# A change to a kernel

A Trainium2 kernel in raw Bass. Each change is traced through the code before it is run; then its result is given, and at the end why.

## The kernel

This version passes the check below. Parts that the changes do not touch are left out, as marked.

~~~python
from contextlib import ExitStack
import concourse.bass as bass
from concourse import mybir
F32 = mybir.dt.float32
F32R = mybir.dt.float32r
I32 = mybir.dt.int32
ACT = mybir.ActivationFunctionType
ALU = mybir.AluOpType
P = 128
LORA_SCALE = 0.5
class Tile:
    def __init__(self, pair, offset):
        self.pair, self.offset = pair, offset
        self.parity = offset % 2
    def __add__(self, n):
        return Tile(self.pair, self.offset + n)
    def __sub__(self, n):
        return Tile(self.pair, self.offset - n)
    def times(self, k, plus=0):
        return self.pair * (2 * k) + (k * self.offset + plus)
    def of_parity(self, k):
        return self.pair * k + k * (self.offset // 2 + 1)
def build(nc, x_rows, x_cols, w_gu, w_down, a_all, b_all, w_mix, idx_lora, idx_mix, out):
    TILES, _, H = x_rows.shape
    HC = H // P
    F = w_gu.shape[3]
    SAMPLES = 4
    ROWS = P // SAMPLES
    RANK = b_all.shape[1]
    SR = SAMPLES * RANK
    NS = 3
    SW = (SR + F) // NS
    starts = [max(0, SW * j - SR) for j in range(NS)]
    widths = [SW * (j + 1) - SR - starts[j] for j in range(NS)]
    assert NS * SW == SR + F and SW % 2 == 0 and SW <= 512
    FC = -(-F // P)
    chunk_rows = [min(P, F - P * k) for k in range(FC)]
    batches = [range(0, starts[1] // P), range(starts[1] // P, starts[2] // P), range(starts[2] // P, FC)]
    BATCH = max(len(b) for b in batches)
    AGU = HC * 2 * RANK
    AD = FC * RANK
    BD0 = 2 * F
    BROW = 2 * F + H
    STAGE = 2 * H
    HH = H // 2
    assert 2 * SR == P and 2 * max(widths) <= STAGE and HH + SR <= 512
    with ExitStack() as ctx:
        def sb(name, shape, dt=F32):
            return ctx.enter_context(nc.sbuf_tensor(name, shape, dt))
        def bank(name):
            return ctx.enter_context(nc.psum_tensor(name, [P, 512], F32))
        def sem(name):
            return ctx.enter_context(nc.semaphore(name))
        wgu_hi = sb("wgu_hi", [P, 2, HC, SR + F], F32R)
        wgu_lo = sb("wgu_lo", [P, 2, HC, SR + F], F32R)
        wd_hi = sb("wd_hi", [P, FC, H + SR], F32R)
        wd_lo = sb("wd_lo", [P, FC, H + SR], F32R)
        stage = sb("stage", [P, 2, STAGE])
        a_raw = sb("a_raw", [P, 2, SAMPLES, AGU + AD])
        b_raw = sb("b_raw", [P, BROW])
        b_gu = sb("b_gu", [P, 2, F], F32R)
# ... lines 62 to 68 left out
        xr = sb("xr", [P, 2, H])
        h_hi = sb("h_hi", [P, H], F32R)
        h_lo = sb("h_lo", [P, H], F32R)
        act_sb = sb("act_sb", [P, F])
# ... lines 73 to 79 left out
        tdt_lo = sb("tdt_lo", [P, P], F32R)
        own = sb("own", [P, SR])
        ident = sb("ident", [P, P])
        idx = sb("idx", [1, 2, idx_lora.shape[0]], I32)
        gu_ps = [bank(f"gu_ps{n}") for n in range(3)]
        d_banks = ctx.enter_context(nc.psum_tensor("d_banks", [P, 2, 512], F32))
        d_ps = d_banks[:, :, 0:HH]
# ... lines 87 to 89 left out
        t_bank = bank("t_bank")
        tt_ps = t_bank[:, 0:2 * P].rearrange("p (g n) -> p g n", g=2)
        tdt_ps = t_bank[:, 2 * P:3 * P]
        idx_ld = sem("idx_ld")
        w_ld = [sem(f"w_ld{n}") for n in range(3)]
        xt_ld = sem("xt_ld")
        a_ld = [sem(f"a_ld{n}") for n in range(2)]
        b_ld = [sem(f"b_ld{n}") for n in range(2)]
# ... lines 98 to 104 left out
        mix_zero = sem("mix_zero")
        w_hi_done = sem("w_hi_done")
        w_done = sem("w_done")
        xt_hi_done = sem("xt_hi_done")
        xt_done = sem("xt_done")
        agu_hi_done = sem("agu_hi_done")
        agu_done = sem("agu_done")
# ... lines 112 to 142 left out
        pieces = []
        for j in range(NS):
            for g in range(2):
                for c in range(0, HC, 2):
                    fs = slice(starts[j], starts[j] + widths[j])
                    ws = slice(SR + starts[j], SR + starts[j] + widths[j])
                    pieces.append((wgu_hi[:, g, c:c + 2, ws], wgu_lo[:, g, c:c + 2, ws],
                                   w_gu[g, c:c + 2, :, fs].rearrange("c p f -> p c f"), P, 2, widths[j]))
        GU_PIECES = len(pieces)
        for k in range(0, FC, 2):
            n = min(2, FC - k)
            r = chunk_rows[k] if n == 1 else P
            pieces.append((wd_hi[0:r, k:k + n, 0:H], wd_lo[0:r, k:k + n, 0:H],
                           w_down[k:k + n, 0:r, :].rearrange("c p f -> p c f"), r, n, H))
        def slot(n):
            _, _, _, r, c, w = pieces[n]
            flat = xr[:, :, :].rearrange("p a f -> p (a f)") if n % 3 == 2 else stage[:, n % 3, :]
            return flat[0:r, 0:c * w].rearrange("p (c f) -> p c f", c=c)
        def piece_of(g, j, c):
            return (j * 2 + g) * (HC // 2) + c // 2
        def b_half(tile):
            return (slice(0, SR), slice(SR, P)) if tile.parity == 0 else (slice(SR, P), slice(0, SR))
        def gu_cols(j):
            return slice(starts[j], starts[j] + widths[j])
        def gu_out(j, g):
            return gu_ps[(2 * j + g) % 3][:, SW - widths[j]:SW]
        def a_gu_to(w):
            return w[:, :, :, 0:SR].rearrange("p g c (s r) -> p s (g c) r", s=SAMPLES)
        def a_gu_from(tile):
            return a_raw[:, tile.parity, :, 0:AGU].rearrange("p s (n r) -> p s n r", r=RANK)
        def a_down_to(w):
            return w[:, :, H:].rearrange("p k (s r) -> p s k r", s=SAMPLES)
        def a_down_from(tile):
            return a_raw[:, tile.parity, :, AGU:].rearrange("p s (k r) -> p s k r", r=RANK)
        block = ctx.enter_context(nc.Block())
        @block.sync
        def _(sp):
            def load_xt(tile, first=False):
                at = sp.snap(tile.times(1))
                if not first:
                    sp.wait_ge(xt_done, tile.times(1))
                sp.dma_start(xt_raw[:], x_cols[bass.ds(at, 1)].rearrange("a p c n -> p (a c) n")
                             ).then_inc(xt_ld, 16)
            def load_a(tile, first=False):
                which = [sp.value_load(idx[0:1, 0, bass.ds(tile.times(SAMPLES, s), 1)], min_val=0,
                                       max_val=a_all.shape[0] - 1) for s in range(SAMPLES)]
                if not first:
                    sp.wait_ge(ad_done, tile.times(1, -1))
                for s in range(SAMPLES):
                    sp.dma_start(a_raw[:, tile.parity, s, :],
                                 a_all[bass.ds(which[s], 1)].rearrange("a p n -> (a p) n")
                                 ).then_inc(a_ld[tile.parity], 16)
            def load_b(tile, first=False):
                which = [sp.value_load(idx[0:1, 0, bass.ds(tile.times(SAMPLES, s), 1)], min_val=0,
                                       max_val=b_all.shape[0] - 1) for s in range(SAMPLES)]
                if not first:
                    sp.wait_ge(bd_done, tile.times(1, -1))
                for s in range(SAMPLES):
                    at = SR * tile.parity + RANK * s
                    sp.dma_start(b_raw[at:at + RANK, :],
                                 b_all[bass.ds(which[s], 1)].rearrange("a r n -> (a r) n")
                                 ).then_inc(b_ld[tile.parity], 16)
            def load_mix(tile, first=False):
                which = [sp.value_load(idx[0:1, 1, bass.ds(tile.times(SAMPLES, s), 1)], min_val=0,
                                       max_val=w_mix.shape[0] - 1) for s in range(SAMPLES)]
                if not first:
                    sp.wait_ge(mix_done, tile.times(1))
                for s in range(SAMPLES):
                    rs = slice(ROWS * s, ROWS * (s + 1))
                    sp.dma_start(mix_raw[rs, rs], w_mix[bass.ds(which[s], 1)].rearrange("a c d -> (a c) d")
                                 ).then_inc(mix_ld, 16)
            def load_x(tile, first=False):
                at = sp.snap(tile.times(1))
                if not first:
                    sp.wait_ge(stored[tile.parity], (tile - 2).of_parity(16))
                sp.dma_start(xr[:, tile.parity, :], x_rows[bass.ds(at, 1)].rearrange("a p h -> (a p) h")
                             ).then_inc(x_ld[tile.parity], 16)
            def store(tile):
                at = sp.snap(tile.times(1))
                sp.wait_ge(out_done, tile.times(1, 1))
                sp.dma_start(out[bass.ds(at, 1)].rearrange("a p h -> (a p) h"), xr[:, tile.parity, :]
                             ).then_inc(stored[tile.parity], 16)
            def load_piece(n):
                if n >= 3:
                    sp.wait_ge(w_done, n - 2)
                sp.dma_start(slot(n), pieces[n][2]).then_inc(w_ld[n % 3], 16)
            sp.dma_start(idx[0:1, 0, :], idx_lora.rearrange("(a n) -> a n", a=1)).then_inc(idx_ld, 16)
            sp.dma_start(idx[0:1, 1, :], idx_mix.rearrange("(a n) -> a n", a=1)).then_inc(idx_ld, 16)
            t0 = Tile(0, 0)
            load_xt(t0, first=True)
            sp.wait_ge(idx_ld, 32)
            load_a(t0, first=True)
            for n in range(0, 6):
                load_piece(n)
            load_b(t0, first=True)
            for n in range(6, 8):
                load_piece(n)
            load_xt(t0 + 1)
            load_a(t0 + 1, first=True)
            for n in range(8, 12):
                load_piece(n)
            load_b(t0 + 1, first=True)
            for n in range(12, len(pieces)):
                load_piece(n)
            sp.wait_ge(mix_zero, 1)
            load_mix(t0, first=True)
            load_xt(t0 + 2)
            sp.wait_ge(w_done, len(pieces))
            load_x(t0, first=True)
            load_a(t0 + 2)
            load_b(t0 + 2)
            def step(i, more=True, head=False):
                if more:
                    load_xt(i + 2)
                load_mix(i)
                if more:
                    load_a(i + 2)
                load_x(i, first=head)
                if more:
                    load_b(i + 2)
                store(i - 1)
# ... lines 264 to 271 left out
            for tile in (last - 1, last):
                sp.wait_ge(stored[tile.parity], tile.of_parity(16))
        @block.gpsimd
        def _(pool):
            nc.gpsimd.memset(ident[:], 0.0).then_inc(zeroed, 1)
            pool.wait_ge(zeroed, 1)
            nc.gpsimd.affine_select(out=ident[:], in_=ident[:], compare_op=ALU.not_equal, fill=1.0, base=0,
                                    pattern=[[-1, P]], channel_multiplier=1).then_inc(consts, 1)
            nc.gpsimd.memset(mix_raw[:], 0.0).then_inc(mix_zero, 1)
        @block.scalar
        def _(act):
            def hi(dst, src):
                return nc.scalar.activation(dst, src, ACT.Copy)
            def weights(n):
                act.wait_ge(w_ld[n % 3], 16 * (n // 3 + 1))
                hi(pieces[n][0], slot(n)).then_inc(w_hi_done, 1)
            def xt(tile, first=False):
                act.wait_ge(xt_ld, tile.times(16, 16))
                if not first:
                    act.wait_ge(up_mm, tile.times(NS, -NS))
                hi(xt_hi[:, tile.parity], xt_raw[:]).then_inc(xt_hi_done, 1)
            def a_gu(tile, first=False):
                act.wait_ge(a_ld[tile.parity], tile.of_parity(16 * SAMPLES))
                if not first:
                    act.wait_ge(t_mm, tile.times(1))
                hi(a_gu_to(wgu_hi), a_gu_from(tile)).then_inc(agu_hi_done, 1)
            def a_down(tile, first=False):
                act.wait_ge(a_ld[tile.parity], tile.of_parity(16 * SAMPLES))
                if not first:
                    act.wait_ge(dn_mm, tile.times(NS))
                hi(a_down_to(wd_hi), a_down_from(tile)).then_inc(ad_hi_done, 1)
            def b_slice(tile, j, first=False):
                half, _ = b_half(tile)
                act.wait_ge(b_ld[tile.parity], tile.of_parity(16 * SAMPLES))
                if not first:
                    act.wait_ge(up_mm, tile.times(NS, j + 1 - NS))
                hi(b_gu[half, :, gu_cols(j)],
                   b_raw[half, 0:2 * F].rearrange("p (g f) -> p g f", g=2)[:, :, gu_cols(j)]
                   ).then_inc(b_hi_done, 1)
            def b_down(tile, first=False):
                half, _ = b_half(tile)
                act.wait_ge(b_ld[tile.parity], tile.of_parity(16 * SAMPLES))
                if not first:
                    act.wait_ge(d_mm, tile.times(1))
                hi(b_dn[half, :], b_raw[half, BD0:]).then_inc(bd_hi_done, 1)
            def mix(tile, first=False):
                act.wait_ge(mix_ld, tile.times(16 * SAMPLES, 16 * SAMPLES))
                if not first:
                    act.wait_ge(mix_mm, tile.times(1))
                hi(mix_hi[:], mix_raw[:]).then_inc(mix_hi_done, 1)
            def silu(tile, j, first=False):
                q = tile.times(NS, j)
                act.wait_ge(gate_mm, q + 1)
                if not first:
                    act.wait_ge(at_mm, tile.times(NS, -1 if j == 0 else 0))
                nc.scalar.activation(act_sb[:, gu_cols(j)], gu_out(j, 0), ACT.Silu).then_inc(silu_done, 1)
            def act_t(tile, b, first=False):
                s = (tile.parity * NS + b) % 2
                act.wait_ge(at_mm, tile.times(NS, b + 1))
                if not (first and b < 2):
                    act.wait_ge(dn_mm, tile.times(NS, b - 1))
                n = len(batches[b])
                full = n if chunk_rows[batches[b][-1]] == P else n - 1
                last = hi(at_hi[:, s, 0:full, :], tr_ps[:, 0:full * P].rearrange("p (c n) -> p c n", n=P))
                if full < n:
                    r = chunk_rows[-1]
                    last = hi(at_hi[0:r, s, full, :], tr_ps[0:r, full * P:n * P])
                last.then_inc(at_hi_done, 1)
            def t_t(tile):
                act.wait_ge(tt_mm, tile.times(1, 1))
                hi(tt_hi[:], tt_ps).then_inc(tt_hi_done, 1)
            def td_t(tile, first=False):
                act.wait_ge(tdt_mm, tile.times(1, 1))
                if not first:
                    act.wait_ge(d_mm, tile.times(1))
                hi(tdt_hi[:], tdt_ps).then_inc(tdt_hi_done, 1)
            def h_part(tile, first=False):
                act.wait_ge(h_done, tile.times(1, 1))
                if not first:
                    act.wait_ge(mix_mm, tile.times(1))
                hi(h_hi[:], xr[:, tile.parity, :]).then_inc(h_hi_done, 1)
            def step(i, prev=True, nxt=True, head=False, second=False):
                if nxt:
                    xt(i + 1, first=head)
                if prev:
                    mix(i - 1, first=second)
                    act_t(i - 1, 2)
                t_t(i)
                if nxt:
                    a_gu(i + 1)
                silu(i, 0, first=head)
                silu(i, 1, first=head)
                if head:
                    for n in range(8, GU_PIECES):
                        weights(n)
                if nxt:
                    b_slice(i + 1, 0)
                act_t(i, 0, first=head)
                if head:
                    for n in range(GU_PIECES, GU_PIECES + 2):
                        weights(n)
                a_down(i, first=head)
                if nxt:
                    b_slice(i + 1, 1)
                if prev:
                    td_t(i - 1, first=second)
                if head:
                    for n in range(GU_PIECES + 2, GU_PIECES + 4):
                        weights(n)
                silu(i, 2, first=head)
                act_t(i, 1, first=head)
                if head:
                    for n in range(GU_PIECES + 4, len(pieces)):
                        weights(n)
                if prev:
                    h_part(i - 1, first=second)
                if nxt:
                    b_slice(i + 1, 2)
                b_down(i, first=head)
            t0 = Tile(0, 0)
            xt(t0, first=True)
            a_gu(t0, first=True)
            for n in range(0, 6):
                weights(n)
            for j in range(NS):
                b_slice(t0, j, first=True)
            for n in range(6, 8):
                weights(n)
            step(t0, prev=False, head=True)
            step(t0 + 1, second=True)
            with act.Fori(1, (TILES - 2) // 2) as pair:
                step(Tile(pair, 0))
# ... lines 404 to 412 left out
        def _(dve):
            def lo(dst, src, his):
                return nc.vector.tensor_tensor(dst, src, his.bitcast(F32), ALU.subtract)
            def weights(n):
                dve.wait_ge(w_hi_done, n + 1)
                lo(pieces[n][1], slot(n), pieces[n][0]).then_inc(w_done, 1)
            def xt(tile):
                dve.wait_ge(xt_hi_done, tile.times(1, 1))
                lo(xt_lo[:, tile.parity], xt_raw[:], xt_hi[:, tile.parity]).then_inc(xt_done, 1)
            def a_gu(tile):
                dve.wait_ge(agu_hi_done, tile.times(1, 1))
                lo(a_gu_to(wgu_lo), a_gu_from(tile), a_gu_to(wgu_hi)).then_inc(agu_done, 1)
            def a_down(tile):
                dve.wait_ge(ad_hi_done, tile.times(1, 1))
                lo(a_down_to(wd_lo), a_down_from(tile), a_down_to(wd_hi)).then_inc(ad_done, 1)
            def b_slice(tile, j):
                half, other = b_half(tile)
                dve.wait_ge(b_hi_done, tile.times(NS, j + 1))
                lo(b_gu[other, :, gu_cols(j)],
                   b_raw[half, 0:2 * F].rearrange("p (g f) -> p g f", g=2)[:, :, gu_cols(j)],
                   b_gu[half, :, gu_cols(j)]).then_inc(b_done, 1)
            def b_down(tile):
                half, other = b_half(tile)
                dve.wait_ge(bd_hi_done, tile.times(1, 1))
                lo(b_dn[other, :], b_raw[half, BD0:], b_dn[half, :]).then_inc(bd_done, 1)
            def mix(tile):
                dve.wait_ge(mix_hi_done, tile.times(1, 1))
                lo(mix_lo[:], mix_raw[:], mix_hi[:]).then_inc(mix_done, 1)
            def mul(tile, j):
                dve.wait_ge(silu_done, tile.times(NS, j + 1))
                dve.wait_ge(up_mm, tile.times(NS, j + 1))
                s = act_sb[:, gu_cols(j)]
                nc.vector.tensor_tensor(s, gu_out(j, 1), s, ALU.mult).then_inc(mul_done, 1)
            def act_t(tile, b):
                s = (tile.parity * NS + b) % 2
                dve.wait_ge(at_hi_done, tile.times(NS, b + 1))
                n = len(batches[b])
                full = n if chunk_rows[batches[b][-1]] == P else n - 1
                last = lo(at_lo[:, s, 0:full, :], tr_ps[:, 0:full * P].rearrange("p (c n) -> p c n", n=P),
                          at_hi[:, s, 0:full, :])
                if full < n:
                    r = chunk_rows[-1]
                    last = lo(at_lo[0:r, s, full, :], tr_ps[0:r, full * P:n * P], at_hi[0:r, s, full, :])
                last.then_inc(at_done, 1)
            def t_mask(tile, first=False):
                dve.wait_ge(t_mm, tile.times(1, 1))
                if not first:
                    dve.wait_ge(tt_mm, tile.times(1))
                for g in range(2):
                    for d in range(2):
                        last = nc.vector.tensor_tensor(t_own[:, g, d, :], gu_ps[g][:, 0:SR], own[:], ALU.mult)
                last.then_inc(t_done, 1)
            def td_mask(tile, first=False):
                dve.wait_ge(dn_mm, tile.times(NS, NS))
                if not first:
                    dve.wait_ge(tdt_mm, tile.times(1))
                for d in range(2):
                    last = nc.vector.tensor_tensor(td_own[:, d, :], td_ps, own[:], ALU.mult)
                last.then_inc(td_done, 1)
            def t_t(tile):
                dve.wait_ge(tt_hi_done, tile.times(1, 1))
                lo(tt_lo[:], tt_ps, tt_hi[:]).then_inc(tt_done, 1)
            def td_t(tile):
                dve.wait_ge(tdt_hi_done, tile.times(1, 1))
                lo(tdt_lo[:], tdt_ps, tdt_hi[:]).then_inc(tdt_done, 1)
            def h_sum(tile):
                dve.wait_ge(d_mm, tile.times(1, 1))
                dve.wait_ge(x_ld[tile.parity], tile.of_parity(16))
                rows = xr[:, tile.parity, :].rearrange("p (a n) -> p a n", a=2)
                nc.vector.tensor_tensor(rows, d_ps, rows, ALU.add).then_inc(h_done, 1)
            def h_part(tile):
                dve.wait_ge(h_hi_done, tile.times(1, 1))
                lo(h_lo[:], xr[:, tile.parity, :], h_hi[:]).then_inc(h_split, 1)
            def out_sum(tile):
                dve.wait_ge(mix_mm, tile.times(1, 1))
                nc.vector.tensor_tensor(xr[:, tile.parity, :], mix_ps, xr[:, tile.parity, :],
                                        ALU.add).then_inc(out_done, 1)
            def step(i, prev=True, nxt=True, head=False, second=False):
                if nxt:
                    xt(i + 1)
                if prev:
                    mix(i - 1)
                    act_t(i - 1, 2)
                t_mask(i, first=head)
                t_t(i)
                if nxt:
                    a_gu(i + 1)
                if prev:
                    td_mask(i - 1, first=second)
                mul(i, 0)
                if head:
                    for n in range(8, GU_PIECES):
                        weights(n)
                if nxt:
                    b_slice(i + 1, 0)
                mul(i, 1)
                act_t(i, 0)
                if head:
                    for n in range(GU_PIECES, GU_PIECES + 2):
                        weights(n)
                a_down(i)
                if nxt:
                    b_slice(i + 1, 1)
                if prev:
                    td_t(i - 1)
                if head:
                    for n in range(GU_PIECES + 2, GU_PIECES + 4):
                        weights(n)
                if prev:
                    h_sum(i - 1)
                act_t(i, 1)
                if head:
                    for n in range(GU_PIECES + 4, len(pieces)):
                        weights(n)
                if prev:
                    h_part(i - 1)
                mul(i, 2)
                if nxt:
                    b_slice(i + 1, 2)
                b_down(i)
                if prev:
                    out_sum(i - 1)
            nc.vector.memset(own[:], 0.0).then_inc(own_zero, 1)
            dve.wait_ge(own_zero, 1)
            for s in range(SAMPLES):
                nc.vector.memset(own[ROWS * s:ROWS * (s + 1), RANK * s:RANK * (s + 1)], LORA_SCALE
                                 ).then_inc(own_set, 1)
            dve.wait_ge(own_set, SAMPLES)
            t0 = Tile(0, 0)
            xt(t0)
            a_gu(t0)
            for n in range(0, 6):
                weights(n)
            for j in range(NS):
                b_slice(t0, j)
            for n in range(6, 8):
                weights(n)
            step(t0, prev=False, head=True)
            step(t0 + 1, second=True)
            with dve.Fori(1, (TILES - 2) // 2) as pair:
                step(Tile(pair, 0))
# ... lines 554 to 565 left out
        def _(pe):
            def t_transpose(tile, first=False):
                pe.wait_ge(t_done, tile.times(1, 1))
                if not first:
                    pe.wait_ge(tt_done, tile.times(1))
                for g in range(2):
                    last = nc.tensor.transpose(tt_ps[:, g, :], t_own[:, g].rearrange("p d n -> p (d n)"),
                                               ident[:])
                last.then_inc(tt_mm, 1)
            def dense(tile, j, g, head=False):
                if j == 0 and g == 0:
                    pe.wait_ge(xt_done, tile.times(1, 1))
                    pe.wait_ge(agu_done, tile.times(1, 1))
                if g == 0:
                    if not (head and j < 2):
                        pe.wait_ge(mul_done, tile.times(NS, j - 1))
                elif not (head and j == 0):
                    pe.wait_ge(silu_done, tile.times(NS, j))
                ps = gu_ps[(2 * j + g) % 3][:, 0:SW]
                p = tile.parity
                for c in range(HC):
                    if head and c % 2 == 0:
                        pe.wait_ge(w_done, piece_of(g, j, c) + 1)
                    w_hi, w_lo = (w[:, g, c, SW * j:SW * (j + 1)] for w in (wgu_hi, wgu_lo))
                    nc.tensor.matmul(ps, xt_hi[:, p, c, :], w_hi, start=(c == 0), stop=False)
                    nc.tensor.matmul(ps, xt_hi[:, p, c, :], w_lo, start=False, stop=False)
# ... lines 592 to 595 left out
            def adapt(tile, j, g):
                if g == 0:
                    if j == 0:
                        pe.wait_ge(tt_done, tile.times(1, 1))
                    pe.wait_ge(b_done, tile.times(NS, j + 1))
                ps = gu_out(j, g)
                nc.tensor.matmul(ps, tt_hi[:, g, :], b_gu[:, g, gu_cols(j)], start=False, stop=False,
                                 skip_group_check=(j == 0))
                nc.tensor.matmul(ps, tt_lo[:, g, :], b_gu[:, g, gu_cols(j)], start=False, stop=True,
                                 skip_group_check=(j == 0)).then_inc(up_mm if g else gate_mm, 1)
            def act_transpose(tile, b, head=False):
                pe.wait_ge(mul_done, tile.times(NS, b + 1))
                if not (head and b == 0):
                    pe.wait_ge(at_done, tile.times(NS, b))
                for n, k in enumerate(batches[b]):
                    r = chunk_rows[k]
                    last = nc.tensor.transpose(tr_ps[0:r, P * n:P * (n + 1)], act_sb[:, P * k:P * k + r],
                                               ident[:])
                last.then_inc(at_mm, 1)
            def down(tile, b, head=False):
                s = (tile.parity * NS + b) % 2
                pe.wait_ge(at_done, tile.times(NS, b + 1))
                if b == 0:
                    pe.wait_ge(ad_done, tile.times(1, 1))
                    if not head:
                        pe.wait_ge(h_done, tile.times(1))
                for n, k in enumerate(batches[b]):
                    if head:
                        pe.wait_ge(w_done, GU_PIECES + k // 2 + 1)
                    r = chunk_rows[k]
                    for t, (a, w) in enumerate(((at_hi, wd_hi), (at_hi, wd_lo), (at_lo, wd_hi))):
                        for half, cols in enumerate((slice(0, HH), slice(HH, H + SR))):
# ... lines 628 to 631 left out
            def td_transpose(tile):
                pe.wait_ge(td_done, tile.times(1, 1))
                nc.tensor.transpose(tdt_ps, td_own[:].rearrange("p d n -> p (d n)"), ident[:]
                                    ).then_inc(tdt_mm, 1)
            def adapt_down(tile):
                pe.wait_ge(tdt_done, tile.times(1, 1))
                pe.wait_ge(bd_done, tile.times(1, 1))
                for half in range(2):
                    cols = b_dn[:, HH * half:HH * (half + 1)]
                    nc.tensor.matmul(d_ps[:, half], tdt_hi[:], cols, start=False, stop=False,
                                     skip_group_check=True)
                    last = nc.tensor.matmul(d_ps[:, half], tdt_lo[:], cols, start=False, stop=True,
                                            skip_group_check=True)
                last.then_inc(d_mm, 1)
            def mix(tile, second=False):
                pe.wait_ge(mix_done, tile.times(1, 1))
                pe.wait_ge(h_split, tile.times(1, 1))
                if not second:
                    pe.wait_ge(out_done, tile.times(1))
                nc.tensor.matmul(mix_ps, mix_hi[:], h_hi[:], start=True, stop=False)
                nc.tensor.matmul(mix_ps, mix_lo[:], h_hi[:], start=False, stop=False)
                nc.tensor.matmul(mix_ps, mix_hi[:], h_lo[:], start=False, stop=True).then_inc(mix_mm, 1)
            def step(i, prev=True, head=False, second=False):
                dense(i, 0, 0, head=head)
                dense(i, 0, 1, head=head)
                if prev:
                    act_transpose(i - 1, 2)
                dense(i, 1, 0, head=head)
                t_transpose(i, first=head)
                if prev:
                    down(i - 1, 2, head=second)
                adapt(i, 0, 0)
                adapt(i, 0, 1)
                adapt(i, 1, 0)
                dense(i, 1, 1, head=head)
                adapt(i, 1, 1)
                act_transpose(i, 0, head=head)
                dense(i, 2, 0, head=head)
                if prev:
                    td_transpose(i - 1)
                dense(i, 2, 1, head=head)
                if prev:
                    adapt_down(i - 1)
                adapt(i, 2, 0)
                adapt(i, 2, 1)
                act_transpose(i, 1, head=head)
                down(i, 0, head=head)
                if prev:
                    mix(i - 1, second=second)
                down(i, 1, head=head)
# ... lines 682 to 696 left out
def kernel(**inputs):
# ... lines 698 to 700 left out
    given = {k: np.asarray(v) for k, v in inputs.items()}
# ... lines 702 to 707 left out
    def by_partition(a):
        a = np.pad(a, ((0, 0), (0, 0), (0, -a.shape[2] % P)))
        return a.reshape(a.shape[0], a.shape[1], -1, P).transpose(0, 3, 2, 1)
# ... lines 711 to 713 left out
    a_gu = np.stack([by_partition(ag), by_partition(au)], axis=2)
# ... lines 715 to 717 left out
    arrays = {
# ... lines 719 to 722 left out
        "a_all": a_all,
        "b_all": b_all,
        "w_mix": given["L1_cond_weights"],
        "idx_lora": given["itok_B_2_6"],
        "idx_mix": given["itok_B_0_15"],
    }
    arrays = {k: np.ascontiguousarray(v) for k, v in arrays.items()}
    nc = bacc.Bacc("TRN2", target_bir_lowering=False, num_devices=1, dynamic_dma_scratch_size=1024)
    args = [nc.dram_tensor(f"in_{k}", v.shape, mybir.dt.from_np(v.dtype), kind="ExternalInput").ap()
            for k, v in arrays.items()]
    out = nc.dram_tensor("out_0", (tiles, P, hidden), F32, kind="ExternalOutput").ap()
# ... lines 734 to 737 left out
~~~

## The check

Each version is built for the chip and then run in the instruction-level simulator with its race detector on. The run must end, and the outputs must be finite and agree with the reference within bounds. A version can fail by a data race, a semaphore race, a deadlock, NaN or inf, wrong values, a read of memory that it has not written, or a refusal by the build. The simulator fills memory that was never written with NaN and refuses most reads of bytes that still belong to an earlier tile.

## Change 1, to the kernel above

~~~diff
--- before.py
+++ after.py
@@ -3,7 +3,6 @@
 from concourse import mybir
 F32 = mybir.dt.float32
 F32R = mybir.dt.float32r
-I32 = mybir.dt.int32
 ACT = mybir.ActivationFunctionType
 ALU = mybir.AluOpType
 P = 128
@@ -41,9 +40,9 @@
     AD = FC * RANK
     BD0 = 2 * F
     BROW = 2 * F + H
-    STAGE = 2 * H
+    STAGE = H
     HH = H // 2
-    assert 2 * SR == P and 2 * max(widths) <= STAGE and HH + SR <= 512
+    assert 2 * SR == P and SW <= STAGE and HH + SR <= 512 and 2 * STAGE <= min(F, SAMPLES * (AGU + AD))
     with ExitStack() as ctx:
         def sb(name, shape, dt=F32):
             return ctx.enter_context(nc.sbuf_tensor(name, shape, dt))
@@ -55,7 +54,7 @@
         wgu_lo = sb("wgu_lo", [P, 2, HC, SR + F], F32R)
         wd_hi = sb("wd_hi", [P, FC, H + SR], F32R)
         wd_lo = sb("wd_lo", [P, FC, H + SR], F32R)
-        stage = sb("stage", [P, 2, STAGE])
+        stage = sb("stage", [P, 4, STAGE])
         a_raw = sb("a_raw", [P, 2, SAMPLES, AGU + AD])
         b_raw = sb("b_raw", [P, BROW])
         b_gu = sb("b_gu", [P, 2, F], F32R)
@@ -80,7 +79,6 @@
         tdt_lo = sb("tdt_lo", [P, P], F32R)
         own = sb("own", [P, SR])
         ident = sb("ident", [P, P])
-        idx = sb("idx", [1, 2, idx_lora.shape[0]], I32)
         gu_ps = [bank(f"gu_ps{n}") for n in range(3)]
         d_banks = ctx.enter_context(nc.psum_tensor("d_banks", [P, 2, 512], F32))
         d_ps = d_banks[:, :, 0:HH]
@@ -90,8 +88,7 @@
         t_bank = bank("t_bank")
         tt_ps = t_bank[:, 0:2 * P].rearrange("p (g n) -> p g n", g=2)
         tdt_ps = t_bank[:, 2 * P:3 * P]
-        idx_ld = sem("idx_ld")
-        w_ld = [sem(f"w_ld{n}") for n in range(3)]
+        w_ld = [sem(f"w_ld{n}") for n in range(10)]
         xt_ld = sem("xt_ld")
         a_ld = [sem(f"a_ld{n}") for n in range(2)]
         b_ld = [sem(f"b_ld{n}") for n in range(2)]
@@ -105,6 +102,7 @@
         mix_zero = sem("mix_zero")
         w_hi_done = sem("w_hi_done")
         w_done = sem("w_done")
+        wd_done = sem("wd_done")
         xt_hi_done = sem("xt_hi_done")
         xt_done = sem("xt_done")
         agu_hi_done = sem("agu_hi_done")
@@ -143,23 +141,35 @@
         pieces = []
         for j in range(NS):
             for g in range(2):
-                for c in range(0, HC, 2):
+                for c in range(HC):
                     fs = slice(starts[j], starts[j] + widths[j])
                     ws = slice(SR + starts[j], SR + starts[j] + widths[j])
-                    pieces.append((wgu_hi[:, g, c:c + 2, ws], wgu_lo[:, g, c:c + 2, ws],
-                                   w_gu[g, c:c + 2, :, fs].rearrange("c p f -> p c f"), P, 2, widths[j]))
+                    pieces.append((wgu_hi[:, g, c, ws], wgu_lo[:, g, c, ws], w_gu[g, c, :, fs]))
         GU_PIECES = len(pieces)
-        for k in range(0, FC, 2):
-            n = min(2, FC - k)
-            r = chunk_rows[k] if n == 1 else P
-            pieces.append((wd_hi[0:r, k:k + n, 0:H], wd_lo[0:r, k:k + n, 0:H],
-                           w_down[k:k + n, 0:r, :].rearrange("c p f -> p c f"), r, n, H))
+        for k, n in enumerate(chunk_rows):
+            pieces.append((wd_hi[0:n, k, 0:H], wd_lo[0:n, k, 0:H], w_down[k, 0:n, :]))
+        slots = [stage[:, n, :] for n in range(4)]
+        slots += [xr[:, n, :] for n in range(2)]
+        a_flat = a_raw[:, 1].rearrange("p s n -> p (s n)")
+        slots += [buf[:, STAGE * n:STAGE * (n + 1)] for buf in (a_flat, act_sb) for n in range(2)]
+        KEPT = len(slots) - 2
+        ACT_PIECES = KEPT + 2
+        def slot_no(n):
+            return n if n < KEPT + 2 else (n - KEPT - 2) % KEPT
         def slot(n):
-            _, _, _, r, c, w = pieces[n]
-            flat = xr[:, :, :].rearrange("p a f -> p (a f)") if n % 3 == 2 else stage[:, n % 3, :]
-            return flat[0:r, 0:c * w].rearrange("p (c f) -> p c f", c=c)
+            to = pieces[n][0]
+            return slots[slot_no(n)][0:to.shape[0], 0:to.shape[1]]
+        def slot_before(n):
+            return None if n < KEPT + 2 else n - KEPT - (2 if n < 2 * KEPT + 2 else 0)
+        def slot_uses(n):
+            return sum(slot_no(m) == slot_no(n) for m in range(n + 1))
+        def piece_split(eng, n):
+            if n < GU_PIECES:
+                eng.wait_ge(w_done, n + 1)
+            else:
+                eng.wait_ge(wd_done, n - GU_PIECES + 1)
         def piece_of(g, j, c):
-            return (j * 2 + g) * (HC // 2) + c // 2
+            return (j * 2 + g) * HC + c
         def b_half(tile):
             return (slice(0, SR), slice(SR, P)) if tile.parity == 0 else (slice(SR, P), slice(0, SR))
         def gu_cols(j):
@@ -184,7 +194,7 @@
                 sp.dma_start(xt_raw[:], x_cols[bass.ds(at, 1)].rearrange("a p c n -> p (a c) n")
                              ).then_inc(xt_ld, 16)
             def load_a(tile, first=False):
-                which = [sp.value_load(idx[0:1, 0, bass.ds(tile.times(SAMPLES, s), 1)], min_val=0,
+                which = [sp.value_load(idx_lora[0:1, bass.ds(tile.times(SAMPLES, s), 1)], min_val=0,
                                        max_val=a_all.shape[0] - 1) for s in range(SAMPLES)]
                 if not first:
                     sp.wait_ge(ad_done, tile.times(1, -1))
@@ -193,7 +203,7 @@
                                  a_all[bass.ds(which[s], 1)].rearrange("a p n -> (a p) n")
                                  ).then_inc(a_ld[tile.parity], 16)
             def load_b(tile, first=False):
-                which = [sp.value_load(idx[0:1, 0, bass.ds(tile.times(SAMPLES, s), 1)], min_val=0,
+                which = [sp.value_load(idx_lora[0:1, bass.ds(tile.times(SAMPLES, s), 1)], min_val=0,
                                        max_val=b_all.shape[0] - 1) for s in range(SAMPLES)]
                 if not first:
                     sp.wait_ge(bd_done, tile.times(1, -1))
@@ -203,7 +213,7 @@
                                  b_all[bass.ds(which[s], 1)].rearrange("a r n -> (a r) n")
                                  ).then_inc(b_ld[tile.parity], 16)
             def load_mix(tile, first=False):
-                which = [sp.value_load(idx[0:1, 1, bass.ds(tile.times(SAMPLES, s), 1)], min_val=0,
+                which = [sp.value_load(idx_mix[0:1, bass.ds(tile.times(SAMPLES, s), 1)], min_val=0,
                                        max_val=w_mix.shape[0] - 1) for s in range(SAMPLES)]
                 if not first:
                     sp.wait_ge(mix_done, tile.times(1))
@@ -223,32 +233,29 @@
                 sp.dma_start(out[bass.ds(at, 1)].rearrange("a p h -> (a p) h"), xr[:, tile.parity, :]
                              ).then_inc(stored[tile.parity], 16)
             def load_piece(n):
-                if n >= 3:
-                    sp.wait_ge(w_done, n - 2)
-                sp.dma_start(slot(n), pieces[n][2]).then_inc(w_ld[n % 3], 16)
-            sp.dma_start(idx[0:1, 0, :], idx_lora.rearrange("(a n) -> a n", a=1)).then_inc(idx_ld, 16)
-            sp.dma_start(idx[0:1, 1, :], idx_mix.rearrange("(a n) -> a n", a=1)).then_inc(idx_ld, 16)
+                if slot_before(n) is not None:
+                    piece_split(sp, slot_before(n))
+                sp.dma_start(slot(n), pieces[n][2]).then_inc(w_ld[slot_no(n)], 16)
             t0 = Tile(0, 0)
             load_xt(t0, first=True)
-            sp.wait_ge(idx_ld, 32)
+            for n in range(0, 4):
+                load_piece(n)
             load_a(t0, first=True)
-            for n in range(0, 6):
+            for n in range(4, 12):
                 load_piece(n)
             load_b(t0, first=True)
-            for n in range(6, 8):
+            for n in range(12, GU_PIECES):
                 load_piece(n)
             load_xt(t0 + 1)
+            for n in range(GU_PIECES, len(pieces)):
+                load_piece(n)
+            piece_split(sp, len(pieces) - 1)
             load_a(t0 + 1, first=True)
-            for n in range(8, 12):
-                load_piece(n)
             load_b(t0 + 1, first=True)
-            for n in range(12, len(pieces)):
-                load_piece(n)
             sp.wait_ge(mix_zero, 1)
             load_mix(t0, first=True)
+            load_x(t0, first=True)
             load_xt(t0 + 2)
-            sp.wait_ge(w_done, len(pieces))
-            load_x(t0, first=True)
             load_a(t0 + 2)
             load_b(t0 + 2)
             def step(i, more=True, head=False):
@@ -278,12 +285,16 @@
             nc.gpsimd.affine_select(out=ident[:], in_=ident[:], compare_op=ALU.not_equal, fill=1.0, base=0,
                                     pattern=[[-1, P]], channel_multiplier=1).then_inc(consts, 1)
             nc.gpsimd.memset(mix_raw[:], 0.0).then_inc(mix_zero, 1)
+            for n in range(GU_PIECES, len(pieces)):
+                pool.wait_ge(w_hi_done, n + 1)
+                nc.gpsimd.tensor_tensor(pieces[n][1], slot(n), pieces[n][0].bitcast(F32), ALU.subtract
+                                        ).then_inc(wd_done, 1)
         @block.scalar
         def _(act):
             def hi(dst, src):
                 return nc.scalar.activation(dst, src, ACT.Copy)
             def weights(n):
-                act.wait_ge(w_ld[n % 3], 16 * (n // 3 + 1))
+                act.wait_ge(w_ld[slot_no(n)], 16 * slot_uses(n))
                 hi(pieces[n][0], slot(n)).then_inc(w_hi_done, 1)
             def xt(tile, first=False):
                 act.wait_ge(xt_ld, tile.times(16, 16))
@@ -322,7 +333,9 @@
             def silu(tile, j, first=False):
                 q = tile.times(NS, j)
                 act.wait_ge(gate_mm, q + 1)
-                if not first:
+                if first:
+                    act.wait_ge(w_done, ACT_PIECES)
+                else:
                     act.wait_ge(at_mm, tile.times(NS, -1 if j == 0 else 0))
                 nc.scalar.activation(act_sb[:, gu_cols(j)], gu_out(j, 0), ACT.Silu).then_inc(silu_done, 1)
             def act_t(tile, b, first=False):
@@ -350,54 +363,63 @@
                 if not first:
                     act.wait_ge(mix_mm, tile.times(1))
                 hi(h_hi[:], xr[:, tile.parity, :]).then_inc(h_hi_done, 1)
-            def step(i, prev=True, nxt=True, head=False, second=False):
-                if nxt:
-                    xt(i + 1, first=head)
-                if prev:
-                    mix(i - 1, first=second)
-                    act_t(i - 1, 2)
+            def first_step(i):
+                xt(i, first=True)
+                for n in range(0, 4):
+                    weights(n)
+                a_gu(i, first=True)
+                for n in range(4, 12):
+                    weights(n)
                 t_t(i)
+                b_slice(i, 0, first=True)
+                for n in range(12, 16):
+                    weights(n)
+                silu(i, 0, first=True)
+                silu(i, 1, first=True)
+                b_slice(i, 1, first=True)
+                for n in range(16, 20):
+                    weights(n)
+                act_t(i, 0, first=True)
+                a_down(i, first=True)
+                for n in range(20, GU_PIECES):
+                    weights(n)
+                b_slice(i, 2, first=True)
+                xt(i + 1, first=True)
+                for n in range(GU_PIECES, GU_PIECES + 6):
+                    weights(n)
+                silu(i, 2, first=True)
+                act_t(i, 1, first=True)
+                for n in range(GU_PIECES + 6, len(pieces)):
+                    weights(n)
+                a_gu(i + 1)
+                for j in range(NS):
+                    b_slice(i + 1, j)
+                b_down(i, first=True)
+            def step(i, nxt=True, second=False):
+                if nxt:
+                    xt(i + 1)
+                mix(i - 1, first=second)
+                act_t(i - 1, 2)
+                t_t(i)
                 if nxt:
                     a_gu(i + 1)
-                silu(i, 0, first=head)
-                silu(i, 1, first=head)
-                if head:
-                    for n in range(8, GU_PIECES):
-                        weights(n)
+                silu(i, 0)
+                silu(i, 1)
                 if nxt:
                     b_slice(i + 1, 0)
-                act_t(i, 0, first=head)
-                if head:
-                    for n in range(GU_PIECES, GU_PIECES + 2):
-                        weights(n)
-                a_down(i, first=head)
+                act_t(i, 0)
+                a_down(i)
                 if nxt:
                     b_slice(i + 1, 1)
-                if prev:
-                    td_t(i - 1, first=second)
-                if head:
-                    for n in range(GU_PIECES + 2, GU_PIECES + 4):
-                        weights(n)
-                silu(i, 2, first=head)
-                act_t(i, 1, first=head)
-                if head:
-                    for n in range(GU_PIECES + 4, len(pieces)):
-                        weights(n)
-                if prev:
-                    h_part(i - 1, first=second)
+                td_t(i - 1, first=second)
+                silu(i, 2)
+                act_t(i, 1)
+                h_part(i - 1, first=second)
                 if nxt:
                     b_slice(i + 1, 2)
-                b_down(i, first=head)
+                b_down(i)
             t0 = Tile(0, 0)
-            xt(t0, first=True)
-            a_gu(t0, first=True)
-            for n in range(0, 6):
-                weights(n)
-            for j in range(NS):
-                b_slice(t0, j, first=True)
-            for n in range(6, 8):
-                weights(n)
-            step(t0, prev=False, head=True)
+            first_step(t0)
             step(t0 + 1, second=True)
             with act.Fori(1, (TILES - 2) // 2) as pair:
                 step(Tile(pair, 0))
@@ -487,51 +509,62 @@
                 dve.wait_ge(mix_mm, tile.times(1, 1))
                 nc.vector.tensor_tensor(xr[:, tile.parity, :], mix_ps, xr[:, tile.parity, :],
                                         ALU.add).then_inc(out_done, 1)
-            def step(i, prev=True, nxt=True, head=False, second=False):
+            def first_step(i):
+                xt(i)
+                for n in range(0, 4):
+                    weights(n)
+                a_gu(i)
+                for n in range(4, 12):
+                    weights(n)
+                t_mask(i, first=True)
+                t_t(i)
+                b_slice(i, 0)
+                for n in range(12, 16):
+                    weights(n)
+                mul(i, 0)
+                b_slice(i, 1)
+                for n in range(16, 20):
+                    weights(n)
+                mul(i, 1)
+                act_t(i, 0)
+                a_down(i)
+                for n in range(20, GU_PIECES):
+                    weights(n)
+                b_slice(i, 2)
+                xt(i + 1)
+                act_t(i, 1)
+                mul(i, 2)
+                a_gu(i + 1)
+                for j in range(NS):
+                    b_slice(i + 1, j)
+                b_down(i)
+            def step(i, nxt=True, second=False):
                 if nxt:
                     xt(i + 1)
-                if prev:
-                    mix(i - 1)
-                    act_t(i - 1, 2)
-                t_mask(i, first=head)
+                mix(i - 1)
+                act_t(i - 1, 2)
+                t_mask(i)
                 t_t(i)
                 if nxt:
                     a_gu(i + 1)
-                if prev:
-                    td_mask(i - 1, first=second)
+                td_mask(i - 1, first=second)
                 mul(i, 0)
-                if head:
-                    for n in range(8, GU_PIECES):
-                        weights(n)
                 if nxt:
                     b_slice(i + 1, 0)
                 mul(i, 1)
                 act_t(i, 0)
-                if head:
-                    for n in range(GU_PIECES, GU_PIECES + 2):
-                        weights(n)
                 a_down(i)
                 if nxt:
                     b_slice(i + 1, 1)
-                if prev:
-                    td_t(i - 1)
-                if head:
-                    for n in range(GU_PIECES + 2, GU_PIECES + 4):
-                        weights(n)
-                if prev:
-                    h_sum(i - 1)
+                td_t(i - 1)
+                h_sum(i - 1)
                 act_t(i, 1)
-                if head:
-                    for n in range(GU_PIECES + 4, len(pieces)):
-                        weights(n)
-                if prev:
-                    h_part(i - 1)
+                h_part(i - 1)
                 mul(i, 2)
                 if nxt:
                     b_slice(i + 1, 2)
                 b_down(i)
-                if prev:
-                    out_sum(i - 1)
+                out_sum(i - 1)
             nc.vector.memset(own[:], 0.0).then_inc(own_zero, 1)
             dve.wait_ge(own_zero, 1)
             for s in range(SAMPLES):
@@ -539,15 +572,7 @@
                                  ).then_inc(own_set, 1)
             dve.wait_ge(own_set, SAMPLES)
             t0 = Tile(0, 0)
-            xt(t0)
-            a_gu(t0)
-            for n in range(0, 6):
-                weights(n)
-            for j in range(NS):
-                b_slice(t0, j)
-            for n in range(6, 8):
-                weights(n)
-            step(t0, prev=False, head=True)
+            first_step(t0)
             step(t0 + 1, second=True)
             with dve.Fori(1, (TILES - 2) // 2) as pair:
                 step(Tile(pair, 0))
@@ -584,8 +609,8 @@
                 ps = gu_ps[(2 * j + g) % 3][:, 0:SW]
                 p = tile.parity
                 for c in range(HC):
-                    if head and c % 2 == 0:
-                        pe.wait_ge(w_done, piece_of(g, j, c) + 1)
+                    if head:
+                        piece_split(pe, piece_of(g, j, c))
                     w_hi, w_lo = (w[:, g, c, SW * j:SW * (j + 1)] for w in (wgu_hi, wgu_lo))
                     nc.tensor.matmul(ps, xt_hi[:, p, c, :], w_hi, start=(c == 0), stop=False)
                     nc.tensor.matmul(ps, xt_hi[:, p, c, :], w_lo, start=False, stop=False)
@@ -621,7 +646,7 @@
                         pe.wait_ge(h_done, tile.times(1))
                 for n, k in enumerate(batches[b]):
                     if head:
-                        pe.wait_ge(w_done, GU_PIECES + k // 2 + 1)
+                        piece_split(pe, GU_PIECES + k)
                     r = chunk_rows[k]
                     for t, (a, w) in enumerate(((at_hi, wd_hi), (at_hi, wd_lo), (at_lo, wd_hi))):
                         for half, cols in enumerate((slice(0, HH), slice(HH, H + SR))):
@@ -723,8 +748,8 @@
         "a_all": a_all,
         "b_all": b_all,
         "w_mix": given["L1_cond_weights"],
-        "idx_lora": given["itok_B_2_6"],
-        "idx_mix": given["itok_B_0_15"],
+        "idx_lora": given["itok_B_2_6"][None],
+        "idx_mix": given["itok_B_0_15"][None],
     }
     arrays = {k: np.ascontiguousarray(v) for k, v in arrays.items()}
     nc = bacc.Bacc("TRN2", target_bir_lowering=False, num_devices=1, dynamic_dma_scratch_size=1024)
~~~

### Trace

1. The diff, in order.
 - `I32` and the SBUF tile `idx` go. `STAGE` becomes `H`, with a new assert; `stage` becomes four slots.
 - `idx_ld` goes, `w_ld` grows from 3 to 10 semaphores, and `wd_done` is new.
 - `pieces` hold one chunk each. `slots` also take in `xr`, `a_raw[:, 1]` and `act_sb`. `slot_no`, `slot_before`, `slot_uses` and `piece_split` are new; `piece_of` is recounted.
 - `value_load` reads `idx_lora` and `idx_mix` in DRAM, which are now `[1, n]`.
 - The sync prologue is reordered.
 - GpSimd gains a loop that splits the `w_down` pieces.
 - `silu(first=True)` waits `w_done >= ACT_PIECES`.
 - ScalarE and VectorE get a `first_step`; their `step` loses `prev` and `head`.
 - PE waits use `piece_split`; its printed step order is untouched.

2. Shapes. The literals 8 and 12 of the passing prologue, with `NS * 2 * HC / 2` pieces, fit HC = 4, so H = 512 and `GU_PIECES` is now 24. F is not printed; F = 1376 would give SW = 480, widths 416, 480, 480, FC = 11 and 35 pieces. `2 * STAGE` is 1024, below 1376 and below 4 * 304 = 1216. With these values the assert holds. SBUF changes little: `stage` stays 2048 words and `idx` leaves.

3. Does slot recycling name the right predecessor? There are ten slots and KEPT = 8. Pieces 0..9 take slots 0..9. Piece 10 takes slot 0, and `slot_before(10)` = 0. Piece 17 takes slot 7, predecessor 7. Piece 18 takes slot 0, predecessor 10. Piece 34 takes slot 0, predecessor 26, guarded by `wd_done >= 3`. `slot_uses(18)` is 3, so ACT waits 48 on `w_ld[0]`. Each slot has its own semaphore, and a refill waits for the split of the old piece, which itself waited for the load. The counts agree.

4. Can the borrowed buffers be overwritten early?
 - `act_sb` holds only pieces 8 and 9; the first silu waits `w_done >= 10`, and that VectorE count implies that both ACT reads are finished.
 - `a_raw[:, 1]` is refilled by `load_a(t0 + 1)` after `piece_split(sp, len(pieces) - 1)`, which is `wd_done >= 11`. VectorE's splits are covered too, because loading piece 31 waited `w_done >= 24`.
 - `xr` is loaded after the same wait. No early overwrite here.

5. Is the GpSimd subtract legal? Its operands `wd_lo`, `slot(n)` and `wd_hi` are all SBUF, so the Trainium skill's ban on GpSimd touching PSUM is not met. `w_hi_done >= n + 1` orders it after ACT; ACT emits 0..34 in order. Each output goes to `wd_done`, which PE `down` waits through `piece_split(pe, GU_PIECES + k)`.

6. `value_load` from DRAM: the inputs are in DRAM before the start and the index bounds are unchanged. Whether the builder takes a DRAM source is not shown, so it stays an open, minor risk.

7. Now the first tile, engine by engine. ACT runs `xt`, weights 0..3, `a_gu`, weights 4..11, then `t_t(i)`, which waits `tt_mm >= 1`. PE needs pieces 0..11 for `dense(0,0)`, `dense(0,1)` and `dense(1,0)`: `piece_of(0, 1, 3)` = 11. VectorE has split exactly 0..11 before `t_mask`. `t_mask` waits `t_mm`, whose increment lies in left-out lines of `dense`. Then `t_transpose` raises `tt_mm` to 1, ACT's `t_t` goes, and VectorE's `t_t` raises `tt_done` to 1. No stall so far.

8. Next, ACT runs `b_slice(i, 0, first=True)`: `b_ld[0] >= 64` is met, since `load_b(t0)` sits behind piece 11, which needs only `w_done >= 2`. `b_hi_done` is 1. VectorE's `b_slice(i, 0)` brings `b_done` to 1. Weights 12..15 refill slots 2..5, all split. PE's `adapt(0,0)` waits `b_done >= 1` and raises `gate_mm` to 1; `adapt(0,1)` raises `up_mm` to 1. ACT's `silu(i, 0)` passes on `gate_mm >= 1` and `w_done >= 10`. VectorE's `mul(i, 0)` follows.

9. Who supplies `gate_mm` 2 for the next ACT instruction?
 - ACT's `silu(i, 1, first=True)` has q = 1 and waits `gate_mm >= 2`.
 - The second gate increment comes from `adapt(i, 1, 0)`, which first runs `pe.wait_ge(b_done, tile.times(NS, j + 1))`, that is `b_done >= 2`.
 - `b_done` 2 comes from VectorE's `b_slice(i, 1)`, after `dve.wait_ge(b_hi_done, tile.times(NS, j + 1))`, that is `b_hi_done >= 2`.
 - `b_hi_done` is raised only in ACT's `b_slice`. In `first_step` the order is `silu(i, 0, first=True)`, `silu(i, 1, first=True)`, `b_slice(i, 1, first=True)`. The needed instruction is behind the waiting one on ACT's own stream.

10. Could some other increment break the ring? Another PE order does not help: every remaining gate increment of tile 0 is in `adapt` with j = 1 or 2, needing `b_done` 2 or 3. The old prologue ran all three `b_slice(t0, j, first=True)` before `step(t0, ...)`, so `b_hi_done` was 3 before any silu; that loop was removed and the slices were spread through `first_step`. The Trainium skill states that the engines run separate instruction streams and meet only through semaphores, and that ScalarE's queue is strict FIFO, so `b_slice(i, 1)` cannot overtake the silu. The ring is closed.

11. The other places. From `t0 + 1` on, `first_step` prepares all three slices of the next tile before `step` begins, so the ring would not recur there. VectorE's `act_t(i, 1)` before `mul(i, 2)` matches its place in `step`; at `silu(i, 2)` ACT has already issued `b_slice(i, 2)`. The left-out lines of `down` and `kernel` bear on none of this.

12. Weighing. Reuse of the slots is ordered, and no race shows before the stall. The DRAM `value_load` and the GpSimd operand types are possible refusals only. The ring ACT silu 1 → PE adapt(1,0) → VectorE b_slice 1 → ACT b_slice 1 is met on every schedule in the first tile. The forecast is a deadlock.

Verdict before the run: it deadlocks (chance of passing: 3 in 100).

### Result

The version deadlocked.

~~~text
DeadlockException: Deadlock detected!
simulate(): machine quiescent with 25 timeline(s) still parked — deadlock:
  core 0 I-1564: parked on SemWait { wait: SyncWait { sync_type: semaphore, id: 125, ant_name: Some("w_hi_done"), wait_mode: sem_ge_imm, wait_value: Some(25), wait_reg: None }, receive_overhead_ns: 35 }
  core 0 I-1631: parked on SemWait { wait: SyncWait { sync_type: semaphore, id: 140, ant_name: Some("gate_mm"), wait_mode: sem_ge_imm, wait_value: Some(2), wait_reg: None }, receive_overhead_ns: 4 }
  core 0 I-2057: parked on SemWait { wait: SyncWait { sync_type: semaphore, id: 134, ant_name: Some("b_hi_done"), wait_mode: sem_ge_imm, wait_value: Some(2), wait_reg: None }, receive_overhead_ns: 7 }
[cut]
~~~

## Trying a fix

Step 9 found it: `gate_mm` 2 is ScalarE's `silu(i, 1)`, `b_hi_done` 2 VectorE's `b_slice(i, 1)`; `w_hi_done` 25 is GpSimd's piece 24, merely downstream. The slice must precede silu 1; between the silus it mirrors VectorE's `mul(i, 0)`, `b_slice(i, 1)`.

~~~diff
--- before.py
+++ after.py
@@ -376,6 +376,6 @@
                     weights(n)
                 silu(i, 0, first=True)
+                b_slice(i, 1, first=True)
                 silu(i, 1, first=True)
-                b_slice(i, 1, first=True)
                 for n in range(16, 20):
                     weights(n)
~~~

`silu(i, 0)` needs only `b_done` 1. Then ScalarE's slice gives `b_hi_done` 2, VectorE gives `b_done` 2, and `adapt(i, 1, 0)` gives `gate_mm` 2. Slice 2 already precedes `silu(i, 2)`, and `w_hi_done` 25 follows the load of piece 24. No count or space changes, and `b_ld[0]` is already waited for. The remaining risk is a race or value fault after the old stall, in borrowed slots or left-out lines; recounting them shows none. Chance of passing: 88 in 100.

The patched version passed the check.

The pass confirms that moving ScalarE's slice 1 ahead of `silu(i, 1)` cures the ring; the patched version was not run on a chip. It adds no further order and gives up no part of the change. By the code, slice 1 could also stand before `silu(i, 0)`. The forecast says of "left-out lines" that "recounting them shows none"; those lines are not printed and could not be recounted, so that part was a guess.

## Why change 1 failed

The rule is that an engine with an in-order stream must not wait for a count whose chain of producers leads back to an instruction later on that same stream. It comes from the Trainium skill, which gives each engine its own instruction stream and ScalarE a strict FIFO. Before the change, the loop over `b_slice(t0, j, first=True)` ran ahead of any silu. A chip would hang too (not run).

The trace in hindsight. The forecast of a deadlock was right. Step 9 decided it and step 10 closed the ring; both hold.

Step 2's HC = 4 was inferred, and the message's 25 fits it: 24 `GU_PIECES` plus one. Its F = 1376 remains a guess, and so do the 35 pieces, piece 34 and `wd_done >= 11` drawn from it in steps 3 to 5. Step 7 took `t_mm` from left-out lines; the parked `silu` shows that the flow got past it. Step 11 is loose in crediting `first_step` from `t0 + 1` on: it prepares only the slices of `t0 + 1`, and each `step` prepares those of the tile after its own. Its conclusion that the ring does not recur stands.

Step 6's doubt about `value_load` from DRAM, and step 12's over GpSimd's operand types, are settled for the build: the simulator ran the failing version, and the patched version passed.

To carry over. When a prologue that prepared all slices is spread between their consumers, follow each consumer's wait through every engine back to its producer, and check that the producer does not stand later on the waiting engine's own in-order stream.
